# A change to a kernel

A Trainium2 kernel in raw Bass. Each change is traced through the code before it is run; then its result is given, and at the end why.

## The inputs

From the reference program:

~~~python
kernel_name = 'mk_gnn_resnorm_d1_gnn_r64_fb4d2c'
_drawn_inputs = setup_inputs
def setup_inputs(seed: int=0):
    np.random.seed(seed)
    _w = jnp.asarray
    def _rec_inputs():
        import jax
        import jax.numpy as jnp
        _gk = jax.random.key(seed)
        x = -8.776e-05 + 1 * jax.random.normal(jax.random.fold_in(_gk, 1), (50000, 512), jnp.float32)
        _s = jax.random.randint(jax.random.fold_in(_gk, 2), (6250,), 0, 50000, jnp.int32)
        _d = jax.random.randint(jax.random.fold_in(_gk, 3), (6250,), 0, 50000, jnp.int32)
        _loop = jnp.arange(50000, dtype=jnp.int32)
        src = jnp.concatenate([_s, _d, _loop])
        dst = jnp.concatenate([_d, _s, _loop])
        _o = jnp.argsort(dst, stable=True)
        src = src[_o]
        dst = dst[_o]
        return (x, src, dst)
    x, src, dst = _rec_inputs()
    def _L0_gnn_setup():
        import jax, jax.numpy as jnp
        import numpy as np
        N_NODES = 10000
        N_EDGES = 2500
        D_IN = 512
        D_OUT = 512
        key = jax.random.key(seed)
        k_x, k_e, k_wl, k_wr = jax.random.split(key, 4)
        x = jax.random.normal(k_x, (N_NODES, D_IN), dtype=jnp.float32)
        edge_index = jax.random.randint(k_e, (2, N_EDGES), 0, N_NODES, dtype=jnp.int64)
        scale = 1.0 / np.sqrt(D_IN)
        W_l = jax.random.normal(k_wl, (D_IN, D_OUT), dtype=jnp.float32) * scale
        W_r = jax.random.normal(k_wr, (D_IN, D_OUT), dtype=jnp.float32) * scale
        b = jnp.zeros((D_OUT,), dtype=jnp.float32)
        return {'x': x, 'edge_index': edge_index, 'W_l': W_l, 'W_r': W_r, 'b': b}
    _L0_gnn_all = _L0_gnn_setup()
    _L0_gnn_in = {k: v for k, v in _L0_gnn_all.items() if k in ('W_l', 'W_r', 'b')}
    del _L0_gnn_all
    return {'x': x, 'src': src, 'dst': dst, 'L0_gnn_W_l': _L0_gnn_in['W_l'], 'L0_gnn_W_r': _L0_gnn_in['W_r'], 'L0_gnn_b': _L0_gnn_in['b']}
def setup_inputs(seed=0):
    import zlib
    import numpy as np
    out = dict(_drawn_inputs(seed))
    spreads = {'L0_gnn_b': (0.0, 0.1)}
    factors = {}
    for name, (base, spread) in spreads.items():
        noise = np.random.default_rng([zlib.crc32(name.encode()), seed]).standard_normal(out[name].shape)
        drawn = base * np.exp(spread * noise) if base else spread * noise
        out[name] = jnp.asarray(drawn.astype(out[name].dtype))
    for name, factor in factors.items():
        out[name] = (out[name] * factor).astype(out[name].dtype)
    return out
~~~

## The kernel

This version passes the check below. Parts that the changes do not touch are left out, as marked.

~~~python
from contextlib import ExitStack
import concourse.bass as bass
from concourse import mybir
def gnn_layer(nc, x, src, dst, w_l, w_r, bias, out):
    f32, f32r, i32 = mybir.dt.float32, mybir.dt.float32r, mybir.dt.int32
    ALU = mybir.AluOpType
    ACT = mybir.ActivationFunctionType
    P = nc.NUM_PARTITIONS
    N, D = x.shape
    E = src.shape[0]
    R = E - N
    K = D // P
    EPS = 1e-5
    EDGE_ROWS, EDGE_TAIL = E // P, E % P
    CH = -(-(EDGE_ROWS + 1) // P)
    FULL = (CH - 1) * P
    COLS = CH * P
    ROW_BITS = P.bit_length() - 1
    BITS = (N - 1).bit_length()
    ET = -(-R // P)
    R_LAST = R - (ET - 1) * P
    NTILES = -(-N // P)
    N_LAST = N - (NTILES - 1) * P
    EARLY = 44
    BASE = EARLY * P
    NP = -(-(NTILES - EARLY) // 2)
    MERGE_ROUND, FIND_ROUND = 4, 8
    SKIP = 1 << 20
# ... lines 29 to 31 left out
    corr = nc.dram_tensor("correction_rows", (ET * P, D), f32, kind="Internal").ap()
    early_product = nc.dram_tensor("early_product", (BASE, D), f32, kind="Internal").ap()
    joined = nc.dram_tensor("joined", (ET * P,), f32, kind="Internal").ap()
    ctx = ExitStack()
    with ctx:
        def sb(name, shape, dt):
            return ctx.enter_context(nc.sbuf_tensor(name, shape, dt))
        def sem(name):
            return ctx.enter_context(nc.semaphore(name))
        eye3 = sb("eye3", [P, 3 * P], f32)
        eye = eye3[:, P:2 * P]
        ones = sb("ones", [P, P], f32)
        zeros = sb("zeros", [P, P], f32)
# ... lines 45 to 51 left out
        X = sb("X", [P, 4, 2, D], f32)
# ... lines 53 to 55 left out
        Z = sb("Z", [P, 4, 2, D], f32)
        O = sb("O", [P, 2, 2, D], f32)
# ... lines 58 to 64 left out
        l_x, l_h, l_cor, l_z, l_u, l_o = (sb(f"light_{n}", [P, D], f32) for n in ("x", "h", "cor", "z", "u", "o"))
        l_stats, l_mv = sb("l_stats", [P, nc.vector.BN_STATS_DIM], f32), sb("l_mv", [P, 2], f32)
        l_var_eps, l_rstd, l_shift = sb("l_var_eps", [P, 1], f32), sb("l_rstd", [P, 1], f32), sb("l_shift", [P, 1], f32)
        l_now = sb("l_now", [P, 1], i32)
        e_x, e_t, e_out = (l_x, l_h), (l_cor, l_z), (l_u, l_o)
        dst_idx, src_idx = sb("dst_idx", [P, ET], i32), sb("src_idx", [P, ET], i32)
        dst_f = sb("dst_f", [P, 1 + ET], f32)
        rdeg = sb("rdeg", [P, ET], f32)
        xs = [sb(f"xs{b}", [P, D], f32) for b in range(4)]
        xd = [sb(f"xd{b}", [P, D], f32) for b in range(4)]
        diff = [sb(f"diff{b}", [P, D], f32) for b in range(2)]
        join_row = sb("join_row", [P, 4, P], f32)
        sums = sb("sums", [P, 2, K, P], f32)
        s_hi = [sb(f"s_hi{b}", [P, K, P], f32r) for b in range(2)]
        s_lo = [sb(f"s_lo{b}", [P, K, P], f32r) for b in range(2)]
        c_out = sb("c_out", [P, 2, D], f32)
        Xi = X[:].bitcast(i32)
        rowed = [Xi[:, 2 * b:2 * b + 2].rearrange("p a t (c j) -> p (a t c) j", j=2 * P) for b in range(2)]
        assert 2 * CH * 2 * P <= 2 * 2 * D
        row_mask = sb("row_mask", [P, 2 * CH, 2 * P], i32)
        rowed_f = sb("rowed_f", [P, 2 * CH, 2 * P], f32)
        loops = [w_sum[:, 2 * b:2 * b + 2].bitcast(i32).rearrange("p a (c j) -> p (a c) j", j=2 * P) for b in range(2)]
        loops_f = wr_raw[:, 0:2].rearrange("p a (c j) -> p (a c) j", j=2 * P)
        loop_mask = row_mask[:, CH:]
        col = [cor[b][:].bitcast(i32) for b in range(2)]
# ... lines 90 to 92 left out
        e_dst = cor[3][:, 0].bitcast(i32).rearrange("p (c j) -> p c j", j=P)
        e_next = cor[3][:, 1].bitcast(i32).rearrange("p (c j) -> p c j", j=P)
        e_pos = Z[:, 0, 0].bitcast(i32).rearrange("p (c j) -> p c j", j=P)
        e_other = Z[:, 0, 1].bitcast(i32).rearrange("p (c j) -> p c j", j=P)
        e_loop = Z[:, 1, 0].bitcast(i32).rearrange("p (c j) -> p c j", j=P)
        e_rank = Z[:, 1, 1].bitcast(i32).rearrange("p (c j) -> p c j", j=P)
        e_src = Z[:, 2, 0].bitcast(i32).rearrange("p (c j) -> p c j", j=P)
        upto = O[:, 0, 0, 0:1 + NTILES]
        none = O[:, 0, 1, 0:NTILES]
        dst_c = O[:, 1, 0, P:P + ET].bitcast(i32)
        t_dst = O[:, 1, 1, 0:1 + P]
        t_same = O[:, 1, 1, P + 16:P + 16 + P]
        t_run = sums[:, 0, 0]
        t_whole = sums[:, 0, 1]
        t_count = sums[:, 0, 2]
        t_rdeg = sums[:, 0, 3]
        row_ends = sb("row_ends", [1, 3, P], f32)
        pT = [ctx.enter_context(nc.psum_tensor(f"pT{b}", [P, 2, D], f32)) for b in range(2)]
        pH = [ctx.enter_context(nc.psum_tensor(f"pH{b}", [P, 2, D], f32)) for b in range(2)]
        before_ps = pH[1][:, 1, 0:NTILES]
        t_dst_ps = pH[1][0:ET, 1, 0:P]
        t_before_ps = pH[1][0:ET, 1, P:P + 1]
        carry_ps = pH[1][0:ET, 1, P + 4:P + 5]
        ends_ps = pH[1][0:1, 1, P + 8:P + 8 + 2 * ET]
        rdeg_in_ps = pH[1][:, 1, 3 * P:3 * P + ET]
        pads_zero, edges_in, srcs_in, bias_in, weights_in = sem("pads_zero"), sem("edges_in"), sem("srcs_in"), sem("bias_in"), [sem(f"weights_in{k}") for k in range(K)]
        eye_clear, consts, pos_made = sem("eye_clear"), sem("consts"), sem("pos_made")
        w_summed, ws_rounded, ws_split = sem("w_summed"), sem("ws_rounded"), sem("ws_split")
        wl_rounded, wl_split = sem("wl_rounded"), sem("wl_split")
        dve_step, rows_zero, rows_moved, merged = sem("dve_step"), sem("rows_zero"), sem("rows_moved"), sem("merged")
        loops_moved, loops_merged = sem("loops_moved"), sem("loops_merged")
        dst_padded, dst_ready, dst_found = sem("dst_padded"), sem("dst_ready"), sem("dst_found")
        upto_ready, before_ready = sem("upto_ready"), sem("before_ready")
        t_ready, t_scanned, ends_ready = sem("t_ready"), sem("t_scanned"), sem("ends_ready")
        carry_ready, carry_col, t_deg, rdeg_ps, rdeg_ready = (sem("carry_ready"), sem("carry_col"), sem("t_deg"),
                                                             sem("rdeg_ps"), sem("rdeg_ready"))
        idx_ready = sem("idx_ready")
        gate, dve_gate = sem("gate"), sem("dve_gate")
        xs_in = [sem(f"xs_in{b}") for b in range(4)]
        xd_in = [sem(f"xd_in{b}") for b in range(4)]
        list_made, list_stored = sem("list_made"), sem("list_stored")
        row_in = [sem(f"row_in{b}") for b in range(4)]
        diff_made = sem("diff_made")
        turned, sums_made, s_hi_made, s_lo_made, c_product, c_made = (sem("turned"), sem("sums_made"),
                                                                     sem("s_hi_made"), sem("s_lo_made"),
                                                                     sem("c_product"), sem("c_made"))
        c_stored = [sem(f"c_stored{b}") for b in range(2)]
        x_in = [sem(f"x_in{b}") for b in range(4)]
        cor_in = [sem(f"cor_in{b}") for b in range(4)]
        transposed, hi_made, lo_made, product, z_made, silu_made = (sem("transposed"), sem("hi_made"), sem("lo_made"),
                                                                   sem("product"), sem("z_made"), sem("silu_made"))
        u_made, stats_made, mv_made, eps_added, rstd_made, shift_made, normed = (
            sem("u_made"), sem("stats_made"), sem("mv_made"), sem("eps_added"), sem("rstd_made"),
            sem("shift_made"), sem("normed"))
        cor_reset, node_ready = sem("cor_reset"), sem("node_ready")
        stored = [sem(f"stored{b}") for b in range(2)]
        early_x_in = [sem(f"early_x_in{b}") for b in range(2)]
        early_stored = [sem(f"early_stored{b}") for b in range(2)]
        early_transposed, early_hi, early_copied, early_lo, early_done, early_kept = (
            sem("early_transposed"), sem("early_hi"), sem("early_copied"), sem("early_lo"),
            sem("early_done"), sem("early_kept"))
        light_in, light_now, light_reset, light_cor_in, light_z, light_silu, light_u = (
# ... lines 155 to 159 left out
        block = ctx.enter_context(nc.Block())
        def fixed(v):
            return isinstance(v, int)
        def wait(eng, s, v):
            if not fixed(v) or v > 0:
                eng.wait_ge(s, v)
        def steps(eng, n, step):
            rounds = n // 4
            peeled(0, 8, step)
            looped(eng, 2, rounds - 1, step)
            peeled(4 * (rounds - 1), n, step)
        def peeled(first, end, step):
            for t in range(first, end):
                step(t, t // 4, t % 4)
        def looped(eng, first, end, step):
            with eng.Fori(first, end) as q:
                for u in range(4):
                    step(4 * q + u, q, u)
        def light_tail(light, first, end):
            for k in range(first, end):
                light(k // 4, k % 4)
        def light_at(l, step):
            if not fixed(l) or 0 <= l < EARLY:
                step(l)
        def shifted(t, q, u, by, n, step):
            if not fixed(t) or 0 <= t + by < n:
                step(t + by, q + (u + by) // 4, (u + by) % 4)
        def single(t, step):
            step(t, t // 4, t % 4)
        def ring(q, u, n):
            return u % n, q * (4 // n) + u // n
        def pair_shape(j):
            return (1, N_LAST) if fixed(j) and j == NP - 1 else (2, P)
        @block.sync
        def _(sp):
            def load_early(t, q, u):
                b = u % 2
                wait(sp, early_transposed, t - 1)
                sp.dma_start(e_x[b][:], x[bass.ts(t, P), :]).then_inc(early_x_in[b], 16)
            def store_early(t, q, u):
                b = u % 2
                wait(sp, early_kept, t + 1)
                sp.dma_start(early_product[bass.ts(t, P), :], e_out[b][:]).then_inc(early_stored[b], 16)
            def move_early(t, q, u):
                shifted(t, q, u, 2, EARLY, load_early)
                shifted(t, q, u, -1, EARLY, store_early)
# ... lines 206 to 215 left out
            sp.dma_start(e_src[rows:rows + 1, CH - 1, 0:EDGE_TAIL], src[EDGE_ROWS * P:E].rearrange("(p j) -> p j", p=1)
                         ).then_inc(srcs_in, 16)
            sp.dma_start(bias_rows[:], bias.rearrange("(a n) -> a n", a=1).to_broadcast([P, D])).then_inc(bias_in, 16)
            def load_row(t, q, u):
                wait(sp, sums_made, t - 3)
                sp.dma_start(join_row[:, u], joined[bass.ds(t * P, P)].rearrange("(a e) -> a e", a=1)
                             .to_broadcast([P, P])).then_inc(row_in[u], 16)
            peeled(0, 8, move_early)
            looped(sp, 2, EARLY // 4 - 2, move_early)
# ... lines 225 to 232 left out
            def store_c(t, q, u):
                b = u % 2
                wait(sp, c_made, t + 1)
                sp.dma_start(corr[bass.ts(t, P), :], c_out[:, b]).then_inc(c_stored[b], 16)
            def load_x(t, q, u):
                nt, rows = pair_shape(t)
                b, used = ring(q, u, 4)
                wait(sp, u_made, t - 3)
                if nt == 2:
                    sp.dma_start(X[:, b], x[bass.ds(BASE + t * 2 * P, 2 * P), :].rearrange("(a p) n -> p a n", p=P)
                                 ).then_inc(x_in[b], 16)
                else:
                    sp.dma_start(X[0:rows, b, 0], x[BASE + t * 2 * P:N, :]).then_inc(x_in[b], 16)
            def store_out(t, q, u):
                nt, rows = pair_shape(t)
                b = u % 2
                wait(sp, normed, t + 1)
                if nt == 2:
                    sp.dma_start(out[bass.ds(BASE + t * 2 * P, 2 * P), :].rearrange("(a p) n -> p a n", p=P), O[:, b]
                                 ).then_inc(stored[b], 16)
                else:
                    sp.dma_start(out[BASE + t * 2 * P:N, :], O[0:rows, b, 0]).then_inc(stored[b], 16)
            def load_light(l):
                wait(sp, light_u, l)
                sp.dma_start(l_x[:], x[bass.ts(l, P), :]).then_inc(light_in, 16)
                sp.dma_start(l_h[:], early_product[bass.ts(l, P), :]).then_inc(light_in, 16)
            def store_light(l):
                wait(sp, light_normed, l + 1)
                sp.dma_start(out[bass.ts(l, P), :], l_o[:]).then_inc(light_stored, 16)
            def light(q, u):
                if u == 2:
                    light_at(q - 1, store_light)
                if u == 3:
                    light_at(q + 1, load_light)
# ... lines 267 to 269 left out
            def edge_tile(t, q, u):
                shifted(t, q, u, 4, ET, load_row)
                store_c(t, q, u)
                if fixed(t) and ET - 6 <= t < ET - 3:
                    single(t - (ET - 6), load_x)
                if fixed(t) and t == ET - 3:
                    load_light(0)
            steps(sp, ET, edge_tile)
            def move(t, q, u):
                shifted(t, q, u, 3, NP, load_x)
                shifted(t, q, u, -3, NP, store_out)
                light(q, u)
            steps(sp, NP, move)
# ... lines 283 to 288 left out
                sp.wait_ge(stored[b], 16 * (NP // 2))
        @block.gpsimd
        def _(pool):
            g = nc.gpsimd
            g.memset(e_dst[:, CH - 1], 0).then_inc(pads_zero, 1)
            g.memset(e_next[:, CH - 1], 0).then_inc(pads_zero, 1)
            g.memset(e_src[:, CH - 1], 0).then_inc(pads_zero, 1)
            g.iota(e_pos, [[P * P, CH], [1, P]], base=0, channel_multiplier=P).then_inc(pos_made, 1)
            g.memset(eye3[:], 0.0).then_inc(eye_clear, 1)
            pool.wait_ge(eye_clear, 1)
            g.affine_select(out=eye3[:], in_=eye3[:], compare_op=ALU.not_equal, fill=1.0, base=P,
                            pattern=[[-1, 3 * P]], channel_multiplier=1).then_inc(consts, 1)
            g.memset(ones[:], 1.0).then_inc(consts, 1)
            g.memset(zeros[:], 0.0).then_inc(consts, 1)
            g.memset(minus_half[:], -0.5).then_inc(consts, 1)
            g.memset(dst_f[:, 0:1], -1.0).then_inc(consts, 1)
            for b in range(2):
                g.memset(rowed[b][:, :, 0:P], 0).then_inc(rows_zero, 1)
            def split_early(t, q, u):
                b = u % 2
                wait(pool, early_copied, t + 1)
                wait(pool, early_done, t - 1)
                g.tensor_tensor(x_lo[b][:, 0], e_t[b][:].rearrange("p (k r) -> p k r", k=K),
                                x_hi[b][:, 0].bitcast(f32), ALU.subtract).then_inc(early_lo, 1)
            peeled(0, 4, split_early)
            pool.wait_ge(wl_rounded, 1)
            for k in range(K):
                g.tensor_tensor(wl_lo[:, k], wl_raw[:, k], wl_hi[:, k].bitcast(f32), ALU.subtract
                                ).then_inc(wl_split, 1)
                single(4 + k, split_early)
            looped(pool, 2, FIND_ROUND, split_early)
            pool.wait_ge(dst_ready, 1)
            g.affine_select(out=dst_c[:, ET - 1:ET], in_=dst_c[:, ET - 1:ET], compare_op=ALU.is_ge,
                            fill=float(N), base=R_LAST - 1, pattern=[[0, 1]], channel_multiplier=-1
                            ).then_inc(dst_padded, 1)
            def gather(out_, table, idx, rows, bound, s):
                g.indirect_dma_start(out=out_, out_offset=None, in_=table,
                                     in_offset=bass.IndirectOffsetOnAxis(ap=idx, axis=0),
                                     bounds_check=bound, oob_is_err=False).then_inc(s, 16)
            def gather_xd(t, q, u):
                wait(pool, diff_made, t - 3)
                gather(xd[u][:], x, dst_idx[:, t:t + 1], P, N - 1, xd_in[u])
            def gather_xs(t, q, u):
                gather(xs[u][:], x, src_idx[:, t:t + 1], P, N - 1, xs_in[u])
# ... lines 333 to 345 left out
            def gather_cor(t, q, u):
                nt, rows = pair_shape(t)
                b, used = ring(q, u, 4)
                wait(pool, cor_reset, t + 1)
                pool.sem_inc(gate, 1)
                g.tensor_copy(node_now[b][:, 0:nt], node_idx[:, bass.ds(EARLY + 2 * t, nt)]).then_inc(node_ready, 1)
                pool.wait_ge(node_ready, t + 1)
                pool.sem_inc(gate, 1)
                for a in range(nt):
                    gather(cor[b][0:rows, a], corr, node_now[b][0:rows, a:a + 1], rows, ET * P - 1, cor_in[b])
            def gather_light(l):
                wait(pool, light_reset, l + 1)
                pool.sem_inc(gate, 1)
                g.tensor_copy(l_now[:], node_idx[:, bass.ds(l, 1)]).then_inc(light_now, 1)
                pool.wait_ge(light_now, l + 1)
                pool.sem_inc(gate, 1)
                gather(l_cor[:], corr, l_now[:, 0:1], P, ET * P - 1, light_cor_in)
            def light_make_rstd(l):
                wait(pool, light_mv, l + 1)
                wait(pool, light_shift, l)
                wait(pool, light_normed, l)
                pool.sem_inc(gate, 1)
                g.tensor_scalar(l_var_eps[:], l_mv[:, 1:2], EPS, None, ALU.add).then_inc(light_eps, 1)
                pool.wait_ge(light_eps, l + 1)
                g.tensor_tensor(l_rstd[:], l_var_eps[:], minus_half[:, 0:1], ALU.pow).then_inc(light_rstd, 1)
            def light(q, u):
                if u == 0:
                    light_at(q - 1, light_make_rstd)
                if u == 2:
                    light_at(q + 1, gather_light)
            def make_rstd(t, q, u):
                nt, rows = pair_shape(t)
                b = u % 2
                wait(pool, mv_made, 2 * t + 2)
                wait(pool, shift_made, t - 1)
                wait(pool, normed, t - 1)
                pool.sem_inc(gate, 1)
                g.tensor_scalar(var_eps[0:rows, b, 0:nt], mv[0:rows, b, 0:nt, 1], EPS, None, ALU.add
                                ).then_inc(eps_added, 1)
                pool.wait_ge(eps_added, t + 1)
                g.tensor_tensor(rstd[0:rows, b, 0:nt], var_eps[0:rows, b, 0:nt], minus_half[0:rows, 0:nt], ALU.pow
                                ).then_inc(rstd_made, 1)
# ... lines 388 to 390 left out
            def serve(t, q, u):
                shifted(t, q, u, 2, NP, gather_cor)
                shifted(t, q, u, -2, NP, make_rstd)
                light(q, u)
# ... lines 395 to 399 left out
        def _(pe):
            mm = nc.tensor.matmul
            pe.wait_ge(consts, 5)
            def three(ps, hi, lo, w_hi, w_lo, arriving=None):
                terms = [(a, w, k) for k in range(K) for a, w in ((hi, w_hi), (hi, w_lo), (lo, w_hi))]
                for n, (a, w, k) in enumerate(terms):
                    if arriving and n % 3 == 0:
                        pe.wait_ge(arriving, k + 1)
                    last = mm(ps, a[:, k], w[:, k], start=(n == 0), stop=(n == len(terms) - 1))
                return last
            def transpose_early(t, q, u):
                b, used = ring(q, u, 2)
                pe.wait_ge(early_x_in[b], 16 * (used + 1))
                wait(pe, early_copied, t - 1)
                for k in range(K):
                    last = nc.tensor.transpose(pT[b][:, 0, k * P:(k + 1) * P], e_x[b][:, k * P:(k + 1) * P], eye)
                last.then_inc(early_transposed, 1)
            def early_tile(t, q, u):
                shifted(t, q, u, 1, EARLY, transpose_early)
                b = u % 2
                wait(pe, early_hi, t + 1)
                wait(pe, early_lo, t + 1)
                wait(pe, early_kept, t - 1)
                three(pH[0][:, b, :], x_hi[b][:, 0], x_lo[b][:, 0], ws_hi, ws_lo,
                      ws_split if fixed(t) and t == 0 else None).then_inc(early_done, 1)
            single(0, transpose_early)
            peeled(0, 8, early_tile)
            looped(pe, 2, MERGE_ROUND, early_tile)
            def merge(bank, rows):
                for c in range(CH):
                    mm(bank[:, c * P:(c + 1) * P], rows[:, c, P:2 * P], eye, start=(c == 0), stop=False)
                for c in range(CH):
                    lo = 1 if c == 0 else 0
                    last = mm(bank[:, c * P - 1 + lo:(c + 1) * P - 1], rows[:, c, 0:P],
                              eye[:, lo:P], start=False, stop=(c == CH - 1))
                return last
            for a in range(2):
                pe.wait_ge(rows_moved, a + 1)
                merge(pH[1][:, a, :], rowed_f[:, a * CH:(a + 1) * CH]).then_inc(merged, 1)
            looped(pe, MERGE_ROUND, FIND_ROUND, early_tile)
            pe.wait_ge(dst_found, 1)
            nc.tensor.transpose(t_dst_ps, dst_f[:, 1:1 + ET], eye)
            mm(t_before_ps, dst_f[:, 0:ET], eye[:, P - 1:P], start=True, stop=True).then_inc(t_ready, 1)
            single(4 * FIND_ROUND, early_tile)
            pe.wait_ge(t_scanned, 1)
            mm(ends_ps[:, 0:ET], t_run[0:ET, P - 1:P], eye[0:ET, 0:ET], start=True, stop=True)
            mm(ends_ps[:, ET:2 * ET], t_whole[0:ET, P - 1:P], eye[0:ET, 0:ET], start=True, stop=True
               ).then_inc(ends_ready, 1)
            single(4 * FIND_ROUND + 1, early_tile)
            pe.wait_ge(carry_ready, 1)
            mm(carry_ps, row_ends[0:1, 2, 0:ET], ones[0:1, 0:1], start=True, stop=True
               ).then_inc(carry_col, 1)
            peeled(4 * FIND_ROUND + 2, 4 * FIND_ROUND + 4, early_tile)
            pe.wait_ge(t_deg, 1)
            nc.tensor.transpose(rdeg_in_ps, t_rdeg[0:ET, :], eye[0:ET, 0:ET]).then_inc(rdeg_ps, 1)
            single(4 * FIND_ROUND + 4, early_tile)
            pe.wait_ge(loops_moved, 1)
            merge(pH[1][:, 0, :], loops_f).then_inc(loops_merged, 1)
            peeled(4 * FIND_ROUND + 5, 4 * FIND_ROUND + 8, early_tile)
            def turn(t, q, u):
                b = u % 2
                wait(pe, diff_made, t + 1)
                wait(pe, sums_made, t - 1)
                for k in range(K):
                    last = nc.tensor.transpose(pT[b][:, 1, k * P:(k + 1) * P], diff[b][:, k * P:(k + 1) * P], eye)
                last.then_inc(turned, 1)
            single(0, turn)
            peeled(4 * FIND_ROUND + 8, EARLY, early_tile)
            pe.wait_ge(rdeg_ready, 1)
            pe.wait_ge(upto_ready, 1)
            mm(before_ps, eye3[:, P - 1:2 * P - 1], upto[:, 1:1 + NTILES], start=True, stop=False)
            mm(before_ps, eye3[:, 2 * P - 1:3 * P - 1], upto[:, 0:NTILES], start=False, stop=True
               ).then_inc(before_ready, 1)
            pe.wait_ge(early_kept, EARLY - 1)
            pe.wait_ge(wl_split, K)
            def transpose_x(t, q, u):
                nt, rows = pair_shape(t)
                b, used = ring(q, u, 4)
                pe.wait_ge(x_in[b], 16 * (used + 1))
                if fixed(t) and t < 2:
                    pe.wait_ge(sums_made, ET - 1 + t)
                wait(pe, lo_made, t - 1)
                for a in range(nt):
                    for k in range(K):
                        last = nc.tensor.transpose(pT[u % 2][:, a, k * P:k * P + rows],
                                                   X[0:rows, b, a, k * P:(k + 1) * P], eye[0:rows, 0:rows])
                last.then_inc(transposed, 1)
            def edge_tile(t, q, u):
                shifted(t, q, u, 1, ET, turn)
                if fixed(t) and t == ET - 1:
                    single(0, transpose_x)
                b = u % 2
                wait(pe, s_hi_made, t + 1)
                wait(pe, s_lo_made, t + 1)
                wait(pe, c_made, t - 1)
                three(pH[b][:, 0, :], s_hi[b], s_lo[b], wl_hi, wl_lo).then_inc(c_product, 1)
            steps(pe, ET, edge_tile)
            pe.wait_ge(early_kept, EARLY)
            def node_pair(t, q, u):
                shifted(t, q, u, 1, NP, transpose_x)
                nt, rows = pair_shape(t)
                b = u % 2
                wait(pe, hi_made, t + 1)
                wait(pe, lo_made, t + 1)
                if fixed(t) and t < 2:
                    pe.wait_ge(c_made, ET - 1 + t)
                wait(pe, z_made, t - 1)
                for a in range(nt):
                    last = three(pH[b][0:rows, a, :], x_hi[b][:, a, :, 0:rows], x_lo[b][:, a, :, 0:rows],
                                 ws_hi, ws_lo)
                last.then_inc(product, 1)
            steps(pe, NP, node_pair)
        @block.scalar
        def _(act):
            a_ = nc.scalar.activation
            act.wait_ge(pads_zero, 2)
            for tile, first in ((e_dst, 0), (e_next, 1)):
                act.dma_start(tile[:, 0:CH - 1], dst[first:first + FULL * P].rearrange("(c p j) -> p c j", p=P, j=P)
                             ).then_inc(edges_in, 16)
                rows = EDGE_ROWS - FULL
                act.dma_start(tile[0:rows, CH - 1], dst[first + FULL * P:first + EDGE_ROWS * P]
                             .rearrange("(p j) -> p j", j=P)).then_inc(edges_in, 16)
                tail = EDGE_TAIL - first
                act.dma_start(tile[rows:rows + 1, CH - 1, 0:tail], dst[first + EDGE_ROWS * P:E]
                             .rearrange("(p j) -> p j", p=1)).then_inc(edges_in, 16)
            act.preload_act_table_set("silu_and_others")
            def round_early(t, q, u):
                b = u % 2
                wait(act, early_transposed, t + 1)
                wait(act, early_done, t - 1)
                a_(x_hi[b][:, 0], pT[b][:, 0, :].rearrange("p (k r) -> p k r", k=K), ACT.Copy).then_inc(early_hi, 1)
                wait(act, early_lo, t - 1)
                a_(e_t[b][:], pT[b][:, 0, :], ACT.Copy).then_inc(early_copied, 1)
            def keep_early(t, q, u):
                b, used = ring(q, u, 2)
                wait(act, early_done, t + 1)
                wait(act, early_stored[b], 16 * used)
                a_(e_out[b][:], pH[0][:, b, :], ACT.Copy).then_inc(early_kept, 1)
            def early_tile(t, q, u):
                shifted(t, q, u, 1, EARLY, round_early)
                shifted(t, q, u, -1, EARLY, keep_early)
            single(0, round_early)
            for k in range(K):
                act.wait_ge(w_summed, k + 1)
                a_(ws_hi[:, k], w_sum[:, k], ACT.Copy).then_inc(ws_rounded, 1)
            single(0, early_tile)
            a_(wl_hi[:], wl_raw[:], ACT.Copy).then_inc(wl_rounded, 1)
            peeled(1, 8, early_tile)
            looped(act, 2, EARLY // 4 - 1, early_tile)
            def round_sums(t, q, u):
                b = u % 2
                wait(act, sums_made, t + 1)
                wait(act, c_product, t - 1)
                a_(s_hi[b][:], sums[:, b], ACT.Copy).then_inc(s_hi_made, 1)
            def reset_cor(t, q, u):
                wait(act, z_made, t - 3)
                a_(cor[u][:], bias_rows[:].rearrange("p (a n) -> p a n", a=1).to_broadcast([P, 2, D]), ACT.Copy
                   ).then_inc(cor_reset, 1)
            def reset_light(l):
                wait(act, light_z, l)
                a_(l_cor[:], bias_rows[:], ACT.Copy).then_inc(light_reset, 1)
            peeled(EARLY - 4, EARLY, early_tile)
            single(0, round_sums)
            single(EARLY - 1, keep_early)
            act.wait_ge(bias_in, 16)
            act.wait_ge(early_lo, EARLY)
            def edge_tile(t, q, u):
                shifted(t, q, u, 1, ET, round_sums)
                if fixed(t) and t == ET - 5:
                    act.wait_ge(idx_ready, 1)
                    reset_light(0)
                    single(0, reset_cor)
                    single(1, reset_cor)
            steps(act, ET, edge_tile)
            def round_x(t, q, u):
                nt, rows = pair_shape(t)
                b = u % 2
                wait(act, transposed, t + 1)
                wait(act, product, t - 1)
                a_(x_hi[b][:, 0:nt, :, 0:rows],
                   pT[b][:, 0:nt].rearrange("p a (k r) -> p a k r", k=K)[:, :, :, 0:rows], ACT.Copy).then_inc(hi_made, 1)
            def normalise(t, q, u):
                nt, rows = pair_shape(t)
                b, used = ring(q, u, 2)
                wait(act, shift_made, t + 1)
                wait(act, stored[b], 16 * used)
                for a in range(nt):
                    last = a_(O[0:rows, b, a], Z[0:rows, u % 4, a], ACT.Identity, scale=rstd[0:rows, b, a:a + 1],
                              bias=shift[0:rows, b, a:a + 1])
                last.then_inc(normed, 1)
            def silu(t, q, u):
                nt, rows = pair_shape(t)
                b = u % 4
                wait(act, z_made, t + 1)
                a_(Z[0:rows, b, 0:nt], Z[0:rows, b, 0:nt], ACT.Silu).then_inc(silu_made, 1)
            def light_make_silu(l):
                wait(act, light_z, l + 1)
                a_(l_z[:], l_z[:], ACT.Silu).then_inc(light_silu, 1)
            def light_normalise(l):
                wait(act, light_shift, l + 1)
                wait(act, light_stored, 16 * l)
                a_(l_o[:], l_u[:], ACT.Identity, scale=l_rstd[:, 0:1], bias=l_shift[:, 0:1]).then_inc(light_normed, 1)
            def light(q, u):
                if u == 1:
                    light_at(q - 1, light_normalise)
                if u == 2:
                    light_at(q, light_make_silu)
                    light_at(q + 1, reset_light)
            single(0, round_x)
            def node_pair(t, q, u):
                shifted(t, q, u, 2, NP, reset_cor)
                shifted(t, q, u, 1, NP, round_x)
                shifted(t, q, u, -1, NP, silu)
                light(q, u)
                shifted(t, q, u, -3, NP, normalise)
# ... lines 615 to 622 left out
        def _(dve):
            v = nc.vector
            done = [0]
            def then(ins):
                done[0] += 1
                ins.then_inc(dve_step, 1)
                dve.wait_ge(dve_step, done[0])
            def sum_weights(k):
                dve.wait_ge(weights_in[k], 32)
                v.tensor_tensor(w_sum[:, k], wl_raw[:, k], wr_raw[:, k], ALU.add).then_inc(w_summed, 1)
            sum_weights(0)
            for k in range(K):
                if k + 1 < K:
                    sum_weights(k + 1)
                dve.wait_ge(ws_rounded, k + 1)
                v.tensor_tensor(ws_lo[:, k], w_sum[:, k], ws_hi[:, k].bitcast(f32), ALU.subtract).then_inc(ws_split, 1)
            def mark(ins):
                done[0] += 1
                ins.then_inc(dve_step, 1)
            def find_mask(mask, in_, k, lo, hi):
                then(v.tensor_scalar(mask[:, :, lo:hi], in_[:, :, lo:hi], 31 - k, 31,
                                     ALU.logical_shift_left, ALU.arith_shift_right))
            def stay(out_, in_, mask, lo, hi):
                mark(v.scalar_tensor_tensor(out_[:, :, lo:hi], mask[:, :, lo:hi], -1, in_[:, :, lo:hi],
                                            ALU.bitwise_xor, ALU.bitwise_and))
            def go(out_, in_, mask, step, lo, hi):
                to = max(lo - step, 0)
                mark(v.copy_predicated(out_[:, :, to:hi - step], mask[:, :, to + step:hi], in_[:, :, to + step:hi]))
            def settle():
                dve.wait_ge(dve_step, done[0])
            def two(tile):
                return [tile[:, a:a + 1] for a in range(2)]
            def move_edges(halves_out, halves_in, mask, k, step, lo, hi):
                find_mask(mask, halves_in[0], k, lo, hi)
                for o, i in zip(halves_out, halves_in):
                    stay(o, i, mask, lo, hi)
                settle()
                for o, i in zip(halves_out, halves_in):
                    go(o, i, mask, step, lo, hi)
                settle()
            def row_halves(b):
                return [rowed[b][:, 0:CH], rowed[b][:, CH:2 * CH]]
            def move_loops(out_, in_, mask, k, step, lo, hi):
                find_mask(mask, in_, k, lo, hi)
                stay(out_, in_, mask, lo, hi)
                settle()
                go(out_, in_, mask, step, lo, hi)
                settle()
            def loop_row(k):
                move_loops(loops[(k + 1) % 2], loops[k % 2], loop_mask, k, 1 << k, P - (1 << k) + 1, 2 * P)
            def one(tile):
                return tile.rearrange("p (a n) -> p a n", a=1)
            def loop_cols(first, end):
                for n in range(first, end):
                    move_loops(one(loop_col[(n + 1) % 2]), one(loop_col[n % 2]), one(loop_col_mask),
                               ROW_BITS + n, 1 << n, 0, COLS)
# ... lines 679 to 710 left out
            loop_row(1)
            dve.wait_ge(consts, 5)
            dve.wait_ge(t_ready, 1)
            v.tensor_copy(t_dst[0:ET, 1:1 + P], t_dst_ps)
# ... lines 715 to 726 left out
            v.tensor_tensor_scan(row_ends[0:1, 2, 1:ET], row_ends[0:1, 1, 0:ET - 1], row_ends[0:1, 0, 0:ET - 1], 0.0,
                                 ALU.mult, ALU.add).then_inc(carry_ready, 1)
            loop_row(4)
            dve.wait_ge(carry_col, 1)
            then(v.scalar_tensor_tensor(t_count[0:ET], t_whole[0:ET], carry_ps, t_run[0:ET],
                                        ALU.mult, ALU.add))
            then(v.tensor_scalar(t_count[0:ET], t_count[0:ET], 1.0, None, ALU.add))
            v.reciprocal(t_rdeg[0:ET], t_count[0:ET]).then_inc(t_deg, 1)
            loop_row(5)
            loop_row(6)
            v.tensor_copy(loops_f, loops[ROW_BITS % 2]).then_inc(loops_moved, 1)
            dve.wait_ge(rdeg_ps, 1)
            then(v.tensor_copy(rdeg[:], rdeg_in_ps))
            dve.sem_inc(rdeg_ready, 1)
            dve.wait_ge(bias_in, 16)
            def subtract(t, q, u):
                b = u % 2
                r, used = ring(q, u, 4)
                dve.wait_ge(xs_in[r], 16 * (used + 1))
                dve.wait_ge(xd_in[r], 16 * (used + 1))
                wait(dve, turned, t - 1)
                v.tensor_tensor(diff[b][:], xs[r][:], xd[r][:], ALU.subtract).then_inc(diff_made, 1)
            def scan(t, q, u):
                b = u % 2
                r, used = ring(q, u, 4)
                dve.wait_ge(row_in[r], 16 * (used + 1))
                wait(dve, turned, t + 1)
                wait(dve, sums_made, t)
                wait(dve, s_lo_made, t - 1)
                wait(dve, s_hi_made, t - 1)
                for k in range(K):
                    last = v.tensor_tensor_scan(
                        sums[:, b, k], join_row[:, r], pT[b][:, 1, k * P:(k + 1) * P],
                        0.0 if fixed(t) and t == 0 else sums[:, 1 - b, k, P - 1:P], ALU.mult, ALU.add)
                last.then_inc(sums_made, 1)
            def split_sums(t, q, u):
                b = u % 2
                wait(dve, s_hi_made, t + 1)
                wait(dve, c_product, t - 1)
                v.tensor_tensor(s_lo[b][:], sums[:, b], s_hi[b][:].bitcast(f32), ALU.subtract).then_inc(s_lo_made, 1)
            def finish(t, q, u):
                b, used = ring(q, u, 2)
                wait(dve, c_product, t + 1)
                wait(dve, c_stored[b], 16 * used)
                v.scalar_tensor_tensor(c_out[:, b], pH[b][:, 0, :], rdeg[:, bass.ds(t, 1)], bias_rows[:],
                                       ALU.mult, ALU.add).then_inc(c_made, 1)
            def find_nodes():
                dve.wait_ge(before_ready, 1)
                then(v.tensor_tensor(none, upto[:, 1:1 + NTILES], before_ps, ALU.subtract))
                then(v.tensor_scalar(none, none, 0.0, float(SKIP), ALU.is_equal, ALU.mult))
                v.memset(node_idx[:, NTILES:NTILES + 1], SKIP)
                v.scalar_tensor_tensor(node_idx[:, 0:NTILES], upto[:, 1:1 + NTILES], -1.0, none, ALU.add, ALU.add
                                       ).then_inc(idx_ready, 1)
            single(0, subtract)
            single(1, subtract)
            dve.wait_ge(loops_merged, 1)
            then(v.tensor_copy(loop_col[0], pH[1][:, 0]))
            loop_cols(0, col_bits - 3)
            single(0, scan)
            loop_cols(col_bits - 3, col_bits)
            v.memset(upto[:, 0:1], 0.0)
            v.tensor_copy(upto[:, 1:1 + NTILES], loop_col[col_bits % 2][:, 0:NTILES]).then_inc(upto_ready, 1)
            single(0, split_sums)
            def edge_tile(t, q, u):
                shifted(t, q, u, -1, ET, finish)
                shifted(t, q, u, 1, ET, scan)
                shifted(t, q, u, 2, ET, subtract)
                shifted(t, q, u, 1, ET, split_sums)
                if fixed(t) and t == 2:
                    find_nodes()
            steps(dve, ET, edge_tile)
            def split_x(t, q, u):
                nt, rows = pair_shape(t)
                b = u % 2
                wait(dve, hi_made, t + 1)
                v.tensor_tensor(x_lo[b][:, 0:nt, :, 0:rows],
                                pT[b][:, 0:nt].rearrange("p a (k r) -> p a k r", k=K)[:, :, :, 0:rows],
                                x_hi[b][:, 0:nt, :, 0:rows].bitcast(f32), ALU.subtract).then_inc(lo_made, 1)
            def add_cor(t, q, u):
                nt, rows = pair_shape(t)
                b, used = ring(q, u, 4)
                wait(dve, product, t + 1)
                if nt == 2:
                    dve.wait_ge(cor_in[b], 32 * (used + 1))
                else:
                    dve.wait_ge(cor_in[b], 32 * used + 16)
                wait(dve, normed, t - 3)
                v.tensor_tensor(Z[0:rows, b, 0:nt], pH[u % 2][0:rows, 0:nt], cor[b][0:rows, 0:nt], ALU.add
                                ).then_inc(z_made, 1)
            def residual(t, q, u):
                nt, rows = pair_shape(t)
                b = u % 4
                wait(dve, silu_made, t + 1)
                v.tensor_tensor(Z[0:rows, b, 0:nt], Z[0:rows, b, 0:nt], X[0:rows, b, 0:nt], ALU.add
                                ).then_inc(u_made, 1)
            def moments(t, q, u):
                nt, rows = pair_shape(t)
                wait(dve, u_made, t + 1)
                wait(dve, rstd_made, t - 1)
                for a in range(nt):
                    v.bn_stats(stats[0:rows, u % 2, a], Z[0:rows, u % 4, a]).then_inc(stats_made, 1)
                wait(dve, stats_made, 2 * t + nt)
                dve.sem_inc(dve_gate, 1)
                for a in range(nt):
                    v.bn_aggr(mv[0:rows, u % 2, a], stats[0:rows, u % 2, a]).then_inc(mv_made, 3 - nt)
            def make_shift(t, q, u):
                nt, rows = pair_shape(t)
                b = u % 2
                wait(dve, rstd_made, t + 1)
                wait(dve, normed, t - 1)
                v.scalar_tensor_tensor(shift[0:rows, b, 0:nt], mv[0:rows, b, 0:nt, 0], -1.0, rstd[0:rows, b, 0:nt],
                                       ALU.mult, ALU.mult).then_inc(shift_made, 1)
            def light_add(l):
                dve.wait_ge(light_in, 32 * (l + 1))
                dve.wait_ge(light_cor_in, 16 * (l + 1))
                v.tensor_tensor(l_z[:], l_h[:], l_cor[:], ALU.add).then_inc(light_z, 1)
            def light_residual(l):
                wait(dve, light_silu, l + 1)
                wait(dve, light_normed, l)
                v.tensor_tensor(l_u[:], l_z[:], l_x[:], ALU.add).then_inc(light_u, 1)
            def light_moments(l):
                wait(dve, light_u, l + 1)
                wait(dve, light_rstd, l)
                v.bn_stats(l_stats[:], l_u[:]).then_inc(light_stats, 1)
                wait(dve, light_stats, l + 1)
                dve.sem_inc(dve_gate, 1)
                v.bn_aggr(l_mv[:], l_stats[:]).then_inc(light_mv, 1)
            def light_make_shift(l):
                wait(dve, light_rstd, l + 1)
                wait(dve, light_normed, l)
                v.scalar_tensor_tensor(l_shift[:], l_mv[:, 0:1], -1.0, l_rstd[:], ALU.mult, ALU.mult
                                       ).then_inc(light_shift, 1)
            def light(q, u):
                if u == 0:
                    light_at(q - 1, light_make_shift)
                if u == 1:
                    light_at(q, light_add)
                if u == 2:
                    light_at(q, light_residual)
                if u == 3:
                    light_at(q, light_moments)
            single(0, split_x)
            single(ET - 1, finish)
            def node_pair(t, q, u):
                shifted(t, q, u, -1, NP, add_cor)
                shifted(t, q, u, -2, NP, moments)
                shifted(t, q, u, 1, NP, split_x)
                shifted(t, q, u, -1, NP, residual)
                shifted(t, q, u, -2, NP, make_shift)
                light(q, u)
# ... lines 877 to 885 left out
_INS = ["x", "src", "dst", "L0_gnn_W_l", "L0_gnn_W_r", "L0_gnn_b"]
def kernel(**inputs):
# ... lines 888 to 893 left out
    for name in _INS:
        a = _np.ascontiguousarray(inputs[name])
        arrays[f"in_{name}"] = a
        args.append(nc.dram_tensor(f"in_{name}", a.shape, _mybir.dt.from_np(a.dtype), kind="ExternalInput").ap())
    shape = tuple(inputs["x"].shape)
    args.append(nc.dram_tensor("out_0", shape, _mybir.dt.float32, kind="ExternalOutput").ap())
# ... lines 900 to 903 left out
~~~

## The check

Each version is built for the chip and then run in the instruction-level simulator with its race detector on. The run must end, and the outputs must be finite and agree with the reference within bounds. A version can fail by a data race, a semaphore race, a deadlock, NaN or inf, wrong values, a read of memory that it has not written, or a refusal by the build. The simulator fills memory that was never written with NaN and refuses most reads of bytes that still belong to an earlier tile.

## Change 1, to the kernel above

~~~diff
--- before.py
+++ after.py
@@ -74,7 +74,9 @@
         xd = [sb(f"xd{b}", [P, D], f32) for b in range(4)]
         diff = [sb(f"diff{b}", [P, D], f32) for b in range(2)]
         join_row = sb("join_row", [P, 4, P], f32)
-        sums = sb("sums", [P, 2, K, P], f32)
+        RUN = P + 2
+        sums = sb("sums", [P, 2, K, RUN], f32)
+        mask = sb("mask", [P, 2, K, RUN], f32)
         s_hi = [sb(f"s_hi{b}", [P, K, P], f32r) for b in range(2)]
         s_lo = [sb(f"s_lo{b}", [P, K, P], f32r) for b in range(2)]
         c_out = sb("c_out", [P, 2, D], f32)
@@ -102,13 +104,16 @@
         dst_c = O[:, 1, 0, P:P + ET].bitcast(i32)
         t_dst = O[:, 1, 1, 0:1 + P]
         t_same = O[:, 1, 1, P + 16:P + 16 + P]
-        t_run = sums[:, 0, 0]
-        t_whole = sums[:, 0, 1]
-        t_count = sums[:, 0, 2]
-        t_rdeg = sums[:, 0, 3]
+        t_run = sums[:, 0, 0, 0:P]
+        t_whole = sums[:, 0, 1, 0:P]
+        t_count = sums[:, 0, 2, 0:P]
+        t_rdeg = sums[:, 0, 3, 0:P]
         row_ends = sb("row_ends", [1, 3, P], f32)
         pT = [ctx.enter_context(nc.psum_tensor(f"pT{b}", [P, 2, D], f32)) for b in range(2)]
         pH = [ctx.enter_context(nc.psum_tensor(f"pH{b}", [P, 2, D], f32)) for b in range(2)]
+        runs_at = D - 2 * RUN
+        runs = [pT[b][:].rearrange("p a n -> p (a n)")[:, runs_at:runs_at + K * RUN] for b in range(2)]
+        assert K == 4 and runs_at % 2 == 0 and runs_at >= 0
         before_ps = pH[1][:, 1, 0:NTILES]
         t_dst_ps = pH[1][0:ET, 1, 0:P]
         t_before_ps = pH[1][0:ET, 1, P:P + 1]
@@ -133,6 +138,7 @@
         list_made, list_stored = sem("list_made"), sem("list_stored")
         row_in = [sem(f"row_in{b}") for b in range(4)]
         diff_made = sem("diff_made")
+        mask_clear, mask_made, carried = sem("mask_clear"), sem("mask_made"), sem("carried")
         turned, sums_made, s_hi_made, s_lo_made, c_product, c_made = (sem("turned"), sem("sums_made"),
                                                                      sem("s_hi_made"), sem("s_lo_made"),
                                                                      sem("c_product"), sem("c_made"))
@@ -298,6 +304,7 @@
             pool.wait_ge(eye_clear, 1)
             g.affine_select(out=eye3[:], in_=eye3[:], compare_op=ALU.not_equal, fill=1.0, base=P,
                             pattern=[[-1, 3 * P]], channel_multiplier=1).then_inc(consts, 1)
+            g.memset(mask[:], 0.0).then_inc(mask_clear, 1)
             g.memset(ones[:], 1.0).then_inc(consts, 1)
             g.memset(zeros[:], 0.0).then_inc(consts, 1)
             g.memset(minus_half[:], -0.5).then_inc(consts, 1)
@@ -459,12 +466,16 @@
             def turn(t, q, u):
                 b = u % 2
                 wait(pe, diff_made, t + 1)
+                if fixed(t) and t < 2:
+                    pe.wait_ge(early_copied, EARLY - 1 + t)
                 wait(pe, sums_made, t - 1)
                 for k in range(K):
-                    last = nc.tensor.transpose(pT[b][:, 1, k * P:(k + 1) * P], diff[b][:, k * P:(k + 1) * P], eye)
+                    last = nc.tensor.transpose(runs[b][:, k * RUN + 2:(k + 1) * RUN], diff[b][:, k * P:(k + 1) * P],
+                                               eye)
                 last.then_inc(turned, 1)
+            peeled(4 * FIND_ROUND + 8, EARLY - 1, early_tile)
             single(0, turn)
-            peeled(4 * FIND_ROUND + 8, EARLY, early_tile)
+            single(EARLY - 1, early_tile)
             pe.wait_ge(rdeg_ready, 1)
             pe.wait_ge(upto_ready, 1)
             mm(before_ps, eye3[:, P - 1:2 * P - 1], upto[:, 1:1 + NTILES], start=True, stop=False)
@@ -550,7 +561,21 @@
                 b = u % 2
                 wait(act, sums_made, t + 1)
                 wait(act, c_product, t - 1)
-                a_(s_hi[b][:], sums[:, b], ACT.Copy).then_inc(s_hi_made, 1)
+                a_(s_hi[b][:], sums[:, b, :, 2:], ACT.Copy).then_inc(s_hi_made, 1)
+            def expand_mask(t, q, u):
+                b = u % 2
+                r, used = ring(q, u, 4)
+                act.wait_ge(row_in[r], 16 * (used + 1))
+                wait(act, sums_made, t - 1)
+                a_(mask[:, b, :, 2:], join_row[:, r:r + 1].to_broadcast([P, K, P]), ACT.Copy).then_inc(mask_made, 1)
+            def carry(t, q, u):
+                b = u % 2
+                start = runs[b].rearrange("p (k c) -> p k c", k=K)[:, :, 0:2]
+                wait(act, sums_made, t)
+                if fixed(t) and t == 0:
+                    a_(start, zeros[:, 0:2 * K].rearrange("p (k c) -> p k c", k=K), ACT.Copy).then_inc(carried, 1)
+                else:
+                    a_(start, sums[:, 1 - b, :, P:RUN], ACT.Copy).then_inc(carried, 1)
             def reset_cor(t, q, u):
                 wait(act, z_made, t - 3)
                 a_(cor[u][:], bias_rows[:].rearrange("p (a n) -> p a n", a=1).to_broadcast([P, 2, D]), ACT.Copy
@@ -559,12 +584,21 @@
                 wait(act, light_z, l)
                 a_(l_cor[:], bias_rows[:], ACT.Copy).then_inc(light_reset, 1)
             peeled(EARLY - 4, EARLY, early_tile)
+            act.wait_ge(mask_clear, 1)
+            act.wait_ge(consts, 5)
+            single(0, expand_mask)
+            single(1, expand_mask)
+            single(0, carry)
             single(0, round_sums)
+            single(1, carry)
             single(EARLY - 1, keep_early)
+            single(2, expand_mask)
             act.wait_ge(bias_in, 16)
             act.wait_ge(early_lo, EARLY)
             def edge_tile(t, q, u):
                 shifted(t, q, u, 1, ET, round_sums)
+                shifted(t, q, u, 2, ET, carry)
+                shifted(t, q, u, 3, ET, expand_mask)
                 if fixed(t) and t == ET - 5:
                     act.wait_ge(idx_ready, 1)
                     reset_light(0)
@@ -748,22 +782,18 @@
                 v.tensor_tensor(diff[b][:], xs[r][:], xd[r][:], ALU.subtract).then_inc(diff_made, 1)
             def scan(t, q, u):
                 b = u % 2
-                r, used = ring(q, u, 4)
-                dve.wait_ge(row_in[r], 16 * (used + 1))
                 wait(dve, turned, t + 1)
-                wait(dve, sums_made, t)
+                wait(dve, carried, t + 1)
+                wait(dve, mask_made, t + 1)
                 wait(dve, s_lo_made, t - 1)
                 wait(dve, s_hi_made, t - 1)
-                for k in range(K):
-                    last = v.tensor_tensor_scan(
-                        sums[:, b, k], join_row[:, r], pT[b][:, 1, k * P:(k + 1) * P],
-                        0.0 if fixed(t) and t == 0 else sums[:, 1 - b, k, P - 1:P], ALU.mult, ALU.add)
-                last.then_inc(sums_made, 1)
+                v.tensor_tensor_scan(sums[:, b].rearrange("p k c -> p (k c)"), mask[:, b].rearrange("p k c -> p (k c)"),
+                                     runs[b], 0.0, ALU.mult, ALU.add).then_inc(sums_made, 1)
             def split_sums(t, q, u):
                 b = u % 2
                 wait(dve, s_hi_made, t + 1)
                 wait(dve, c_product, t - 1)
-                v.tensor_tensor(s_lo[b][:], sums[:, b], s_hi[b][:].bitcast(f32), ALU.subtract).then_inc(s_lo_made, 1)
+                v.tensor_tensor(s_lo[b][:], sums[:, b, :, 2:], s_hi[b][:].bitcast(f32), ALU.subtract).then_inc(s_lo_made, 1)
             def finish(t, q, u):
                 b, used = ring(q, u, 2)
                 wait(dve, c_product, t + 1)
~~~

### Trace

1. Hunks in order.
- `sums` grows to [P,2,K,130]; new `mask` of the same shape.
- `t_run`…`t_rdeg` are cut to 0:P. `runs[b]` is a flat view of `pT[b]`; D=512, RUN=130, runs_at=252, length 520.
- New semaphores `mask_clear`, `mask_made`, `carried`.
- Pool: memset of `mask` to 0.
- PE: `turn` writes `runs[b]`, waits on `early_copied` for t<2; `turn(0)` moves to after `early_tile(42)`.
- ACT: `round_sums` reads `sums[:, b, :, 2:]`; new `expand_mask` and `carry`; new prologue and edge-loop calls.
- DVE: one `scan` over 520 columns with initial 0.0; waits on `row_in` and `sums_made ≥ t` go, waits on `carried` and `mask_made` come; `split_sums` reads `2:`.

2. Shapes. E=62500, R=12500, ET=98, K=4, EARLY=44. `pT[b]` is 1024 fp32 columns, two banks split at column 512. `runs[b]` covers 252..771. Transpose outputs: k=0 254..381, k=1 384..511, k=2 514..641, k=3 644..771. Does one cross a bank? No: k=1 ends at 511 and k=2 starts at 514. Carry columns are 252-253, 382-383, 512-513, 642-643. So `turn` and `carry` each touch both banks of `pT[b]`, on all 128 partitions. All 520 columns have a writer. The ACT write is fp32, a 4-byte dtype, and the scan has a single PSUM input; both are legal by the Trainium skill, "PSUM — Partial Sum Buffer". Growth is about 4.2 KiB per partition for `mask`; allocations are partly left out, so no total is formed.

3. Scan arithmetic. state = mask·state + data. `mask` columns 0,1 of each run stay 0 from the memset; `expand_mask` writes only `2:`. Column 0 gives state = `sums[:,1-b,k,128]`, column 1 gives state = `sums[:,1-b,k,129]`, the previous tile's last sum. Column 2 gives join[0]·carry + diff, the old recurrence. For t=0 the carry is `zeros`, behind `consts ≥ 5`. The values agree with the old four scans.

4. `mask` ordering. Memset against `expand_mask(0)`: `act.wait_ge(mask_clear, 1)`. `expand_mask(t)` overwrites slot b, last read by `scan(t-2)`; `wait(act, sums_made, t - 1)` means scans 0..t-2 are done. t=2 waits for 1; t=97 waits for 96. `scan(t)` waits `mask_made ≥ t+1`. `join_row[:, u]` reload: `load_row(t)` waits `sums_made ≥ t-3`, so `scan(t-4)` is done, which itself waited for `expand_mask(t-4)`. The dropped `row_in` wait reappears on ACT with the same count. Closed.

5. `sums` ordering. The dropped `sums_made ≥ t` is replaced by `carried ≥ t+1`, and `carry(t)` waits `sums_made ≥ t`. `scan(t)` overwrites `sums[:, b]`, read by `carry(t-1)`; `carried ≥ t+1` covers carries 0..t. Readers `round_sums(t-2)` and `split_sums(t-2)` keep their `t - 1` waits. Nothing is lost here.

6. `turn(0)` against the early phase, bank 0 of `pT[0]`. Last early writer of b=0 is tile 42; `round_early(42)` reads it twice, with `early_hi` then `early_copied`. `turn(0)` waits `early_copied ≥ 43`, tiles 0..42. PE has also waited `early_hi ≥ 43` in `early_tile(42)`. `turn(1)` waits `early_copied ≥ 44` and follows `early_tile(43)` with `early_hi ≥ 44`. Both hold. Is 43 reachable? `transpose_early(42)` is issued in `early_tile(41)`, before `turn(0)`, and ACT runs `round_early(42)` in its `early_tile(41)`. Yes.

7. `carry(0)` against the early phase. It follows `round_early(43)` on ACT, whose wait `early_transposed ≥ 44` covers PE's early writes. It overwrites columns 252-253 and 382-383 that `round_early(42)` read on the same engine; `round_early(43)` waited `early_done ≥ 42` and `early_lo ≥ 42`, which cover tiles to 41 only, but `keep_early(42)` waited `early_done ≥ 43`, which follows `early_hi` and `early_lo` of tile 42. `carry(1)` against `round_early(43)`'s second copy: it waits `sums_made ≥ 1`; `scan(0)` follows `turn(0)`, which waited only `early_copied ≥ 43`. But `scan(0)` also waits `carried ≥ 1`, and `carry(0)` follows `round_early(43)` on ACT, so that pair is ordered too.

8. `carry(t)` against `turn(t)`: is anything between them? PE `turn(t)` waits `diff_made ≥ t+1`, `sums_made ≥ t-1` and, for t<2, `early_copied`. It never waits on `carried`. ACT `carry(t)` waits only `wait(act, sums_made, t)`; it never waits on `turned`.
- t=0: `wait(act, sums_made, 0)` emits nothing. ACT's earlier waits: `early_done ≥ 43` is raised by `early_tile(42)`, just before `turn(0)` on PE; `row_in`, `mask_clear`, `consts` do not come from `turn`. PE's `turn(0)` waits `early_copied ≥ 43`, raised before `carry(0)`. Neither side orders the other through printed lines.
- t=1: `sums_made ≥ 1` implies `turn(0)` only. `round_sums(0)` has the same wait. `turn(1)` sits in PE `edge_tile(0)` and waits `diff_made ≥ 2`, `early_copied ≥ 44`, after `rdeg_ready`, `upto_ready`, `early_kept ≥ 43`, `wl_split`. `upto_ready` follows `scan(0)` on DVE, not `carry(1)`. `early_kept ≥ 43` is `keep_early(42)`, before `carry(0)`. Unordered.
- t=50: `carry(50)` is in ACT `edge_tile(48)` after `round_sums(49)`, waits `sums_made ≥ 50`, implying `turn(49)`. `turn(50)` is in PE `edge_tile(49)`, after `edge_tile(48)` waited `s_hi_made ≥ 49`, i.e. `round_sums(48)`, which precedes `carry(49)`. Unordered.
- t=97: same pattern.
The columns are disjoint, but the banks are the same. The Trainium skill, "PSUM — Partial Sum Buffer", states that two engines on one bank and quadrant at once collide even on disjoint columns, and that guarding must be by bank and quadrant, not by address. A TensorE write and a ScalarE write into both banks of `pT[b]` with no order is such a conflict on every tile.

9. Deadlock check. ACT prologue: `expand_mask(1)` needs `row_in[1] ≥ 16`; the first `load_row` calls on SP are left out (lines 225 to 232), so whether they precede something that needs `keep_early(43)` is not visible. In the loop, `scan(t+1)` needs `carry(t+1)` (needs `scan(t)`), `expand_mask(t+1)` (needs `scan(t-1)`), `turn(t+1)`; ACT order is `round_sums(t+1)`, `carry(t+2)`, `expand_mask(t+3)`, all needing `sums_made ≥ t+2`. Every wait points backward. Counts: `carried` reaches 2+96=98, `mask_made` 3+95=98, matching ET.

10. Node phase. `transpose_x(0)` writes `pT[0]` after `sums_made ≥ 97`, scan 96, the last b=0 reader, which followed `carry(96)`. `transpose_x(1)` waits for 98. Closed.

11. Weighing. Arithmetic, shapes, bank fit and counts hold. The first fault is step 8: `carry(0)` and `turn(0)` write the same banks of `pT[0]` with no ordering, and the gap repeats for all 98 tiles regardless of schedule, with real overlap likely. The same-engine pair of step 7, were it unordered, would be of the same kind. A hang through the unseen SP lines is possible only. The forecast is a data race, as a PSUM bank conflict between ScalarE and TensorE.

Verdict before the run: it fails with a data race (chance of passing: 14 in 100).

### Result

The version failed with a data race.

~~~text
PsumBankConflict: PSUM bank conflict (core 0): Activation WRITE(pT0) and the earlier PE WRITE(pT0) both use PSUM bank 0, partitions 0-31, and nothing orders them: the earlier instruction is PE instruction #724 and engine Activation is only synchronized with PE instructions through #722.
Prior Instruction I-2528 :  PE Matmult out=[dt.float32@pT0_set+384:[[1024, 128], [1, 128]]] in=[dt.float32@eye3_set+128:[[384, 128], [1, 128]], dt.float32@diff0_set+128:[[512, 128], [1, 128]]] start_tensor_calc=True stop_tensor_calc=True is_transpose=True tile_size=(128, 128) tile_position=(0, 0) 
Current Instruction I-3800 : ACT Activation out=[dt.float32@pT0_set+252:[[1024, 128], [130, 4], [1, 2]]] in=[dt.float32@zeros_set:[[128, 128], [1, 8]], 0, 1, 0] func=ActivationFunctionType.Copy  update:S[carried]++1
~~~

## Trying a fix

Step 8 found this. Activation instruction I-3800 is `carry(0)` writing at `pT0` column 252; PE I-2528, instruction #724, is a `turn(0)` transpose in PSUM bank 0. ACT is synchronized only through #722. `carry(t)` must wait for `turned` at every tile.

~~~diff
--- before.py
+++ after.py
@@ -573,4 +573,5 @@
                 start = runs[b].rearrange("p (k c) -> p k c", k=K)[:, :, 0:2]
                 wait(act, sums_made, t)
+                wait(act, turned, t + 1)
                 if fixed(t) and t == 0:
                     a_(start, zeros[:, 0:2 * K].rearrange("p (k c) -> p k c", k=K), ACT.Copy).then_inc(carried, 1)
~~~

Waiting for `turned` at t + 1 puts each carry after its four transposes; `turn(t + 2)` already follows `scan(t)`, which waits for `carry(t)`. In the loop, `turn(t + 2)` needs only `round_sums(t)` and older ACT work, so no cycle appears. The new wait also orders step 7's pairs, already ordered, a second time through `early_copied`. The remaining risk is the prologue: `carry(1)` now holds `keep_early(43)` until `turn(1)`, and SP and Pool lines there are left out. Chance of passing: 84 in 100.

The patched version passed the check.

The run confirms that the patch cures the fault; it was not run on a chip. It gives up any overlap of `carry(t)` with `turn(t)`. "must wait" is too strong: ordering `turn(t)` behind `carry(t)` is another direction, untried. "needs only `round_sums(t)` and older ACT work" is false: `subtract(t + 2)` follows `scan(t + 1)`, which needs `carry(t + 1)`, issued after `round_sums(t)` but before `carry(t + 2)`.

## Why change 1 failed

The rule is in the Trainium skill, "PSUM — Partial Sum Buffer": two engines must be ordered per bank and quadrant, even on disjoint columns. The original kernel had no ScalarE write there: the carry entered `scan` from SBUF, and `scan` waited on `turned`.

A chip would be harmed whenever the writes overlap (not run): that page reports `PSUM_COLLISION`, status 1004, with the ScalarE write mostly dropped, losing the carry; this pairing at disjoint columns was measured on one host only.

The trace in hindsight. Step 8 decided it, its t=0 case included. A number in step 2 is off: `mask` takes 2·4·130·4 = 4160 bytes per partition, about 4.1 KiB rather than 4.2, and nothing rests on it.

Step 8's claim that `row_in` brings no order from `turn` rested on left-out SP lines; the message confirms it for t=0. Step 9's doubt about the unseen `load_row` calls is settled for this check: the failing run reached `carry(0)`, and the patched version ends.

Step 7's second pair, `carry(1)` against the second copy of `round_early(43)`, was not reached. Step 11 calls the same-engine pair "of the same kind", which is false: apart from TensorE's row tiles, a bank conflict is between two engines, and both accesses of that pair are ScalarE's. It was ordered before the patch, through `scan(0)`'s wait on `carried`; the patched version orders it a second way: `carry(1)` waits `turned` ≥ 2, and `turn(1)` waits `early_copied` ≥ 44.

To carry over. When a change adds a ScalarE or VectorE read or write, even in spare columns, to a PSUM tile that TensorE also fills, map both accesses to bank and quadrant. Where they share one, find a chain of waits, direct or through another engine, that puts one access before the other; a common reader waiting on both does not order them.
